# A change to a kernel

A Trainium2 kernel in raw Bass. Each change is traced through the code before it is run; then its result is given, and at the end why.

## The inputs

From the reference program:

~~~python
kernel_name = 'mk_xattn_seq_d4_seqx_r8_5ddb6a'
~~~

The reference program's inputs, by name, type and shape:

~~~text
x: float32 [16, 128, 256]
ctx_2048: float32 [16, 128, 256]
mask_BxS2_ik0: int32 [16, 128]
mask_1x1xSxS2_fc1: float32 [1, 1, 128, 128]
mask_Bx1xSxS2_ff1: float32 [16, 1, 128, 128]
L0_xattn_Wq: float32 [128, 128]
L0_xattn_Wk: float32 [128, 128]
L0_xattn_Wv: float32 [128, 128]
L0_xattn_Wo: float32 [128, 128]
L0_xattn_ln_q_g: float32 [128]
L0_xattn_ln_q_b: float32 [128]
L0_xattn_ln_kv_g: float32 [128]
L0_xattn_ln_kv_b: float32 [128]
L0_xattn_ffn_ln_g: float32 [128]
L0_xattn_ffn_ln_b: float32 [128]
L0_xattn_W1: float32 [128, 256]
L0_xattn_b1: float32 [256]
L0_xattn_W2: float32 [256, 128]
L0_xattn_b2: float32 [128]
L1_xattn_q_w: float32 [256, 256]
L1_xattn_q_b: float32 [256]
L1_xattn_kv_w: float32 [256, 512]
L1_xattn_kv_b: float32 [512]
L1_xattn_out_w: float32 [256, 256]
L1_xattn_out_b: float32 [256]
L1_xattn_postnorm_w: float32 [256]
L1_xattn_mlp_w1: float32 [256, 1024]
L1_xattn_mlp_b1: float32 [1024]
L1_xattn_mlp_w2: float32 [1024, 256]
L1_xattn_mlp_b2: float32 [256]
L2_xattn_ln1_scale: float32 [256]
L2_xattn_ln1_offset: float32 [256]
L2_xattn_wq1: float32 [256, 2048]
L2_xattn_bq1: float32 [2048]
L2_xattn_wk1: float32 [256, 2048]
L2_xattn_bk1: float32 [2048]
L2_xattn_wv1: float32 [256, 2048]
L2_xattn_bv1: float32 [2048]
L2_xattn_wo1: float32 [2048, 256]
L2_xattn_bo1: float32 [256]
L2_xattn_bias_k1: float32 [1, 1, 16, 128]
L2_xattn_bias_v1: float32 [1, 1, 16, 128]
L2_xattn_ln2_scale: float32 [256]
L2_xattn_ln2_offset: float32 [256]
L2_xattn_wq2: float32 [256, 2048]
L2_xattn_bq2: float32 [2048]
L2_xattn_wk2: float32 [256, 2048]
L2_xattn_bk2: float32 [2048]
L2_xattn_wv2: float32 [256, 2048]
L2_xattn_bv2: float32 [2048]
L2_xattn_wo2: float32 [2048, 256]
L2_xattn_bo2: float32 [256]
L2_xattn_bias_k2: float32 [1, 1, 16, 128]
L2_xattn_bias_v2: float32 [1, 1, 16, 128]
L2_xattn_ln_mlp_scale: float32 [256]
L2_xattn_ln_mlp_offset: float32 [256]
L2_xattn_w_fc1: float32 [256, 1024]
L2_xattn_b_fc1: float32 [1024]
L2_xattn_w_fc2: float32 [1024, 256]
L2_xattn_b_fc2: float32 [256]
L3_xattn_ln1_s: float32 [256]
L3_xattn_ln1_b: float32 [256]
L3_xattn_w_qkv: float32 [256, 768]
L3_xattn_b_qkv: float32 [768]
L3_xattn_w_ao: float32 [256, 256]
L3_xattn_b_ao: float32 [256]
L3_xattn_ln2_s: float32 [256]
L3_xattn_ln2_b: float32 [256]
L3_xattn_w_q: float32 [256, 256]
L3_xattn_b_q: float32 [256]
L3_xattn_w_kv: float32 [256, 512]
L3_xattn_b_kv: float32 [512]
L3_xattn_w_co: float32 [256, 256]
L3_xattn_b_co: float32 [256]
L3_xattn_ln3_s: float32 [256]
L3_xattn_ln3_b: float32 [256]
L3_xattn_w1: float32 [256, 1024]
L3_xattn_b1: float32 [1024]
L3_xattn_w2: float32 [1024, 256]
L3_xattn_b2: float32 [256]
~~~

## The kernel

This version passes the check below. Parts that the changes do not touch are left out, as marked.

~~~python
from contextlib import ExitStack
import numpy as np
import concourse.bass as bass
from concourse import mybir
F32 = mybir.dt.float32
F32R = mybir.dt.float32r
BF16 = mybir.dt.bfloat16
I32 = mybir.dt.int32
ALU = mybir.AluOpType
ACT = mybir.ActivationFunctionType
AX = mybir.AxisListType.X
P = 128
B = 16
D = 256
S = 128
H = 16
BANK = 512
SLOT = 32
# ... lines 19 to 24 stand in the diff
    ("l2_bo1", 2),
    ("l2_ln2_g", 2), ("l2_ln2_b", 2), ("l2_bq2", 16), ("l2_bk2", 16), ("l2_bias_k2", 16), ("l2_bias_v2", 16),
    ("l2_bo2", 2),
    ("l2_lnm_g", 2), ("l2_lnm_b", 2), ("l2_b1", 8),
    ("l3_ln1_g", 2), ("l3_ln1_b", 2), ("l3_q_b1", 2), ("l3_k_b1", 2), ("l3_v_b1", 2),
    ("l3_ln2_g", 2), ("l3_ln2_b", 2), ("l3_q_b2", 2), ("l3_k_b2", 2), ("l3_v_b2", 2),
    ("l3_ln3_g", 2), ("l3_ln3_b", 2), ("l3_b1", 8),
]
COL_AT = {}
# ... lines 34 to 41 stand in the diff
    def __init__(self, ap, full, free, jobs):
        self.ap, self.full, self.free, self.jobs = ap, full, free, jobs
    def nth(self, step, job):
        return step * self.jobs + job + 1
class Step:
    def __init__(self, i, k, per):
        self.i, self.k, self.per = i, k, per
        self.n = i * per + k
# ... lines 50 to 79 left out
def clear_semaphores(nc, sems):
    for s in sems:
        nc.gpsimd.sem_clear(s)
    nc.all_engine_barrier()
def load_constants(c):
    nc = c.nc
    loaded, made, shapes_loaded = (c.lasting(n) for n in ("constants_loaded", "constants_made", "shapes_loaded"))
    with nc.Block() as block:
        @block.sync
        def _(sync):
            sync.dma_start(c.shapes[:, :], c.dram["shapes"]).then_inc(shapes_loaded, 16)
            sync.dma_start(c.cols[:, :], c.dram["cols"]).then_inc(loaded, 16)
            sync.dma_start(c.rows[:, :], c.dram["rows"].rearrange("(a n) -> a n", a=1).to_broadcast([P, N_ROWS]))\
                .then_inc(loaded, 16)
            mine = [n for n in WEIGHTS_01 if n.startswith("l0")]
            for name in mine:
                sync.dma_start(c.w[name][:, :, :], c.dram[name]).then_inc(loaded, 16)
            sync.dma_start(c.pos[:, :, :], c.dram["pos"]).then_inc(loaded, 16)
            sync.wait_ge(loaded, 16 * (3 + len(mine)))
        @block.gpsimd
        def _(pool):
            pool.memset(c.ident[:, :], 0.0).then_inc(made, 1)
# ... lines 102 to 115 left out
def load_weights(sync, c, names, loaded):
    for name in names:
        sync.dma_start(c.w[name][:, :, :], c.dram[name]).then_inc(loaded, 16)
def inverse_root(pool, c, chain, at, value, out, eps, n):
    small = c.epsilons[:, 0 if eps == 1e-5 else 1:1 if eps == 1e-5 else 2].unsqueeze(1).to_broadcast([P, n, 1])
    pool.tensor_tensor(out=out, in0=value, in1=small, op=ALU.add).then_inc(chain, 1)
    pool.wait_ge(chain, at + 1)
    return pool.tensor_tensor(out=out, in0=out, in1=c.minus_half[:, 0:n].unsqueeze(2), op=ALU.pow)
def product(pe, out, left, right, start, stop):
    for n, (a, b) in enumerate(((0, 0), (1, 0), (0, 1))):
        last = pe.matmul(out, left[a], right[b], start=(start and n == 0), stop=(stop and n == 2))
    return last
def upper_half(ap):
    return ap.bitcast(BF16)[:, 1::2]
# ... lines 130 to 135 left out
def norm_transposed(c, name, gamma, beta, add=None, ahead_of=None):
    nc = c.nc
    with ExitStack() as ctx:
        def sb(n, shape, dt=F32):
            return ctx.enter_context(nc.sbuf_tensor(f"{name}_{n}", shape, dt))
        sems = []
        def sem(n):
            sems.append(ctx.enter_context(nc.semaphore(f"{name}_{n}")))
            return sems[-1]
        staged = sb("staged", [P, 2, 2, S])
        stats = sb("stats", [P, 2, 6])
        mean_var = sb("mean_var", [P, 2, 2])
        rstd = sb("rstd", [P, 2, 1])
        xn = sb("xn", [P, 2, D])
        psum = [ctx.enter_context(nc.psum_tensor(f"{name}_psum{i}", [P, BANK], F32)) for i in range(4)]
        added = [Bank(psum[i], sem(f"added_full{i}"), sem(f"added_free{i}"), 1) for i in range(2)]
        turned = [Bank(psum[2 + i], sem(f"turned_full{i}"), sem(f"turned_free{i}"), 1) for i in range(2)]
        acc_staged = sem("acc_staged")
        stats_done = sem("stats_done")
        var_done = sem("var_done")
        rstd_done = sem("rstd_done")
        pool_chain = sem("pool_chain")
        xn_done = sem("xn_done")
# ... lines 159 to 173 left out
        block = ctx.enter_context(nc.Block())
        def turn(s):
            return s.i + s.k // 2 + 1
        @block.sync
        def _(sync):
            for bank in added + turned:
                sync.sem_inc(bank.free, 1)
            if ahead_of:
                sync.dma_start(value_rows[:, :, :], c.dram[f"l2_rows{ahead_of}"].rearrange("(a v) n -> a v n", a=1)
                               .to_broadcast([P, 2, H * P])).then_inc(rows_loaded, 16)
                sync.dma_start(wq_T[:, :, :], c.dram[f"l2_wq_T{ahead_of}"]).then_inc(wq_loaded, 16)
# ... lines 185 to 273 left out
            def split(parts, full, done):
                high, low = (part[:, :, :, :].rearrange("p t b s -> p (t b s)") for part in parts)
                dve.tensor_copy(high, full).then_inc(done, 1)
                dve.wait_ge(done, 1)
                dve.tensor_tensor(out=low, in0=full, in1=high.bitcast(F32), op=ALU.subtract).then_inc(done, 1)
# ... lines 279 to 305 left out
def mlp(c, name, w1, b1, w2, func, width, hidden, finish, load_ahead=None):
# ... lines 307 to 311 left out
    with ExitStack() as ctx:
        def sb(n, shape, dt=F32):
            return ctx.enter_context(nc.sbuf_tensor(f"{name}_{n}", shape, dt))
        sems = []
        def sem(n):
            sems.append(ctx.enter_context(nc.semaphore(f"{name}_{n}")))
            return sems[-1]
# ... lines 319 to 321 left out
        psum = [ctx.enter_context(nc.psum_tensor(f"{name}_psum{i}", [P, BANK], F32)) for i in range(8)]
# ... lines 323 to 329 left out
        block = ctx.enter_context(nc.Block())
# ... lines 331 to 346 left out
        def _(pool):
            if not channels:
                with pool.Fori(0, B) as b:
                    pool.tensor_tensor(out=c.x[:, b, :], in0=c.x[:, b, :], in1=c.row(finish), op=ALU.add)\
                        .then_inc(bias_added, 1)
# ... lines 352 to 432 left out
        self.scale = scale
# ... lines 434 to 442 left out
LAYER0 = Narrow("l0", 1, 256, 256, 8, 8.0 ** -0.5, 1, 3, 6, """
    stream0 tail1 stream1 tail2 stream2 score0 stream3 begin0 score1 stream4 score2 score3 tail3 score4
    score5 tail4 begin1 stream5 score6 stream6 score7 begin2 stream7 tail5 stream8 score8 tail6 stream9
    score9 stream10 score10 stream11 score11 score12 stream12 score13 stream13 score14 score15 parts end
    stream14 stream15 turn early0 stream16 early1 early2 blocks""")
# ... lines 448 to 458 left out
def narrow_attention(c, z):
    nc = c.nc
    l0, l1 = z is LAYER0, z is LAYER1
    masked = z.name.startswith("l3")
    cross = z is LAYER3_CROSS
    with ExitStack() as ctx:
        def sb(n, shape, dt=F32):
            return ctx.enter_context(nc.sbuf_tensor(f"{z.name}_{n}", shape, dt))
        sems = []
        def sem(n):
            sems.append(ctx.enter_context(nc.semaphore(f"{z.name}_{n}")))
            return sems[-1]
        QK = sb("QK", [P, 2, z.ct * (z.nq + z.nk)])
        QT = [QK[:, p, 0:z.ct * z.nq].rearrange("p (t q) -> p t q", t=z.ct) for p in range(2)]
        KT = [QK[:, p, z.ct * z.nq:].rearrange("p (t k) -> p t k", t=z.ct) for p in range(2)]
        split = l0 or l1
# ... lines 475 to 482 left out
        V = sb("V", [P, 2, z.kt, H, SLOT])
        neg_max_T = sb("neg_max_T", [P, 2, z.nq], BF16)
        width = z.ct * P
        neg_max = sb("neg_max", [P, z.qt, H])
        neg_max_bf = sb("neg_max_bf", [P, z.qt, P], BF16)
        PT = sb("PT", [P, 3, BANK])
        ctx_den = sb("ctx_den", [P, 4, z.nq])
        rden = sb("rden", [P, z.qt, H, 1])
        ctx_q = sb("ctx_q", [P, z.qt, H, z.dh])
        ctx_T = sb("ctx_T", [P, z.ct, z.nq])
        per = 4 if l0 else 2
        x_T = sb("x_T", [P, per, 4 * P])
        if l0:
            x_in = sb("x_in", [P, 2, 4, P])
# ... lines 497 to 499 left out
            x_in = sb("x_in", [P, 2, D])
# ... lines 501 to 506 left out
            stats = sb("stats", [P, 4, 6])
            mean_var = sb("mean_var", [P, 4, 2])
            rstd = sb("rstd", [P, 4, 1])
            xn = sb("xn", [P, 4, P])
        if l0 or l1:
            r = sb("r", [P, z.qt, width])
            rn = sb("rn", [P, z.qt, width])
            stats_b = sb("stats_b", [P, 2, 6])
            mean_var_b = sb("mean_var_b", [P, 2, 2])
            rstd_b = sb("rstd_b", [P, 2, 1])
# ... lines 517 to 528 left out
        banks = [ctx.enter_context(nc.psum_tensor(f"{z.name}_psum{i}", [P, BANK], F32)) for i in range(8)]
# ... lines 530 to 532 left out
        front = group(0, "front", 2, z.early_jobs + z.score_jobs + 1)
        turned = group(2, "turned", 2, z.turned_jobs)
# ... lines 535 to 544 left out
        set_up = sem("set_up")
        x_loaded = [sem(f"x_loaded{p}") for p in range(2)]
# ... lines 547 to 550 left out
        x_ready = sem("x_ready")
        stats_done = sem("stats_done")
        var_done = sem("var_done")
        rstd_done = sem("rstd_done")
        rstd_part = sem("rstd_part")
        xn_done = sem("xn_done")
# ... lines 557 to 560 left out
        low_ready = sem("low_ready")
# ... lines 562 to 564 left out
        probs_ready = sem("probs_ready")
        rden_done = sem("rden_done")
        stats_b_done = sem("stats_b_done")
        var_b_done = sem("var_b_done")
        rstd_b_part = sem("rstd_b_part")
        rstd_b_done = sem("rstd_b_done")
        rn_done = sem("rn_done")
        ctx.callback(clear_semaphores, nc, sems)
        block = ctx.enter_context(nc.Block())
# ... lines 574 to 578 left out
        def run(eng, stages):
            def period(early_step, score_step, stream_step, tail_step):
                for entry in z.schedule:
                    stage = entry.rstrip("0123456789")
                    step = {"begin": early_step, "early": early_step, "blocks": early_step,
                            "stream": stream_step, "tail": tail_step}.get(stage, score_step)
                    if stage in stages and step is not None:
                        stages[stage](step, int(entry[len(stage):] or 0))
            pipelined4(eng, B, per, period)
        N_JOB = z.early_jobs + z.score_jobs
        T, Q_JOB, K_JOB, V_JOBS = 0, (2 if l1 else 1), 1, ([3, 4] if l1 else [2])
        TURN = list(range(1, 1 + z.qt))
        CTX_T = z.qt + 1
        OUT = CTX_T + 1
# ... lines 593 to 708 left out
                    pool.tensor_tensor(out=x, in0=n, in1=c.pair("l0_q_g"), op=ALU.mult).then_inc(scaled, 1)
                    pool.wait_ge(scaled, b.n + 1)
                    pool.tensor_tensor(out=x, in0=x, in1=c.pair("l0_q_b"), op=ALU.add).then_inc(ln_done, 1)
# ... lines 712 to 741 left out
            def score(b, j):
                if masked:
                    bk, k = F(z.early_jobs + j)
                    pool.wait_ge(bk.free, bk.nth(b.n, k) + 1)
                    p = b.k % 2 if cross else 0
                    pool.tensor_tensor(out=by_head(s_biased[:, j % 2, :]), in0=by_head(s_masked[:, j % 2, :]),
                                       in1=all_heads(mask_add[:, p, 0, :]), op=ALU.add).then_inc(s_ready, 1)
            def tail(b, m):
                if TAIL and m == OUT:
                    pool.wait_ge(var_b_done, b.n + 1)
                    n = z.qt
                    inverse_root(pool, c, rstd_b_part, b.n, mean_var_b[:, 0:n, 1:2], rstd_b[:, 0:n, :],
                                 1e-5 if l0 else 1e-6, n).then_inc(rstd_b_done, 1)
# ... lines 755 to 855 left out
            def turn(b, _):
                bk, k = F(N_JOB)
                pe.wait_ge(max_done, b.times(3, 3))
                pe.wait_ge(bk.free, bk.nth(b.n, k))
                for q in range(z.qt):
                    last = pe.transpose(bk.ap[:, :].bitcast(BF16)[:, q * P:(q + 1) * P], neg_max_bf[:, q, :],
                                        c.ident_bf[:, :])
                last.then_inc(bk.full, 1)
# ... lines 864 to 1046 left out
        def _(dve):
# ... lines 1048 to 1098 left out
            def score(b, j):
# ... lines 1100 to 1126 left out
            def turn(b, _):
                bk, k = F(N_JOB)
                dve.wait_ge(bk.full, bk.nth(b.n, k))
                dve.tensor_copy(neg_max_T[:, b.k % 2, :], bk.ap[:, :].bitcast(BF16)[:, 0:z.nq]).then_inc(bk.free, 1)
            def shift(b, n):
# ... lines 1132 to 1135 left out
                if n >= 2:
                    dve.wait_ge(probs_ready, b.times(4, n - 1))
                dve.tensor_tensor(out=t_shifted[:, n % 2, :], in0=t_masked[:, n % 3, :], in1=bk.ap[:, :],
                                  op=ALU.add).then_inc(bk.free, 1)
            def stream(b, n):
                if masked:
                    if n < z.turned_jobs:
# ... lines 1143 to 1145 left out
                        dve.tensor_tensor(out=by_head(t_masked[:, n % 3, :]), in0=by_head(bk.ap[:, :]),
                                          in1=all_heads(mask_mul[:, p, 1, :]), op=ALU.mult).then_inc(bk.free, 1)
# ... lines 1148 to 1155 left out
            def tail(b, m):
                p = b.k % 2
                bk, k = K(m)
                if m in TURN:
                    q = m - TURN[0]
                    dve.wait_ge(bk.full, bk.nth(b.n, k))
                    slots = bk.ap[:, :].rearrange("p (h s) -> p h s", h=H)
                    dve.reciprocal(rden[:, q, :, :], slots[:, :, z.dh:z.dh + 1]).then_inc(rden_done, 1)
                    dve.wait_ge(rden_done, b.times(z.qt, q + 1))
                    dve.tensor_tensor(out=ctx_q[:, q, :, :], in0=slots[:, :, 0:z.dh],
                                      in1=rden[:, q, :, :].to_broadcast([P, H, z.dh]), op=ALU.mult).then_inc(bk.free, 1)
                elif m == OUT:
# ... lines 1168 to 1181 left out
                    if l0:
                        for q in range(z.qt):
                            last = dve.bn_stats(stats_b[:, q, :], r[:, q, :])
                        last.then_inc(stats_b_done, 1)
                        dve.wait_ge(stats_b_done, b.n + 1)
# ... lines 1187 to 1189 left out
                        last.then_inc(var_b_done, 1)
                        dve.wait_ge(rstd_b_done, b.n + 1)
# ... lines 1192 to 1195 left out
                    else:
                        dve.tensor_tensor_reduce(out=rn[:, 0, :], in0=r[:, 0, :], in1=r[:, 0, :], scale=1.0 / D,
                                                 scalar=0.0, op0=ALU.mult, op1=ALU.add,
                                                 accum_out=mean_var_b[:, 0, 1:2]).then_inc(var_b_done, 1)
                        dve.wait_ge(rstd_b_done, b.n + 1)
                        dve.tensor_scalar(out=rn[:, 0, :], in0=r[:, 0, :], scalar1=rstd_b[:, 0, :], scalar2=None,
# ... lines 1202 to 1207 stand in the diff
    T = G * S
    scale = float(P) ** -0.5
    steps = H * G
    with ExitStack() as ctx:
        def sb(n, shape, dt=F32):
            return ctx.enter_context(nc.sbuf_tensor(f"l2h{a}_{n}", shape, dt))
        sems = []
        def sem(n):
            sems.append(ctx.enter_context(nc.semaphore(f"l2h{a}_{n}")))
            return sems[-1]
# ... lines 1218 to 1220 left out
        V = sb("V", [P, 2, G, P + 1])
# ... lines 1222 to 1227 left out
        PT = sb("PT", [P, T])
        den = sb("den", [P, G])
        rden = sb("rden", [P, G])
        ctx_q = sb("ctx_q", [P, G, P])
        ctx_T = sb("ctx_T", [P, T])
# ... lines 1233 to 1235 left out
        banks = [ctx.enter_context(nc.psum_tensor(f"l2h{a}_psum{i}", [P, BANK], F32)) for i in range(8)]
        def bank(n, what, jobs):
            return Bank(banks[n], sem(f"{what}_full"), sem(f"{what}_free"), jobs)
# ... lines 1239 to 1246 left out
        set_up = sem("set_up")
# ... lines 1248 to 1251 left out
        low_ready = sem("low_ready")
        ctx_low_ready = sem("ctx_low_ready")
        probs_ready = sem("probs_ready")
        den_done = sem("den_done")
        ctx.callback(clear_semaphores, nc, sems)
        block = ctx.enter_context(nc.Block())
# ... lines 1258 to 1261 left out
        def _(sync):
# ... lines 1263 to 1265 left out
            def load(h, p):
                sync.dma_start(weights[:, p, :, :], c.dram[f"l2_heads{a}"][h].rearrange("w p n -> p w n"))\
                    .then_inc(weights_loaded[p], 16)
# ... lines 1269 to 1275 left out
        def _(pool):
            pool.memset(shift[:, :], 0.0).then_inc(set_up, 1)
            pool.memset(V[:, :, :, P:P + 1], 1.0).then_inc(set_up, 1)
# ... lines 1279 to 1301 left out
        def _(pe):
# ... lines 1303 to 1319 left out
            def values(s):
                g = s.k % G
                pe.wait_ge(v_bank.free, s.n + 1)
                for i in range(G):
                    for t in range(2):
                        last = pe.matmul(v_bank.ap[:, i * P:(i + 1) * P], c.ctx_T[:, t, g * G + i, :],
                                         front_w(s, 2)[:, t, :], start=(t == 0), stop=(t == 1))
                last.then_inc(v_bank.full, 1)
# ... lines 1328 to 1400 left out
        def _(act):
# ... lines 1402 to 1409 left out
            def q_or_k(s, which):
# ... lines 1411 to 1413 left out
                act.activation(dst, bk.ap[:, :], ACT.Identity, bias=vector(s, which),
                               scale=1.0).then_inc(bk.free, 1)
# ... lines 1416 to 1422 left out
            def context(s):
                act.wait_ge(pv_bank[0].full, pv_bank[0].nth(s.n, 1))
                act.activation(ctx_T_parts[0][:, :], pv_bank[0].ap[:, :], ACT.Identity, bias=vector(s, 3), scale=1.0)
                act.activation(ctx_T[:, :], pv_bank[0].ap[:, :], ACT.Identity, bias=vector(s, 3), scale=1.0)\
                    .then_inc(pv_bank[0].free, 1)
# ... lines 1428 to 1440 left out
        def _(dve):
            dve.wait_ge(set_up, 2)
            def values(s):
                dve.wait_ge(v_bank.full, s.n + 1)
                bias = c.value_bias[:, bass.ds(head(s) * P, P)].unsqueeze(1).to_broadcast([P, G, P])
                dve.tensor_tensor(out=V[:, s.k % 2, :, 0:P], in0=v_bank.ap[:, :].rearrange("p (i d) -> p i d", i=G),
                                  in1=bias, op=ALU.add).then_inc(v_bank.free, 1)
            def maxima(s):
# ... lines 1449 to 1459 left out
                dve.scalar_tensor_tensor(out=shift[:, G:2 * G], in0=max_all[:, :], scalar=-1.0, in1=shift[:, 0:G],
                                         op0=ALU.mult, op1=ALU.subtract).then_inc(max_done, 1)
# ... lines 1462 to 1471 left out
            def context(s):
                p = s.k % 2
                dve.wait_ge(extra_ready, s.n + 1)
                for j, bk in enumerate(pv_bank):
# ... lines 1476 to 1478 left out
                    dve.tensor_tensor(out=den[:, two].unsqueeze(2), in0=extra_prob[:, p, two].unsqueeze(2),
                                      in1=pv[:, :, P:P + 1], op=ALU.add).then_inc(den_done, 1)
                    dve.wait_ge(den_done, s.times(4, 2 * j + 1))
                    dve.reciprocal(rden[:, two], den[:, two]).then_inc(den_done, 1)
# ... lines 1483 to 1486 left out
            def output(s, t):
# ... lines 1488 to 1490 left out
                dve.tensor_tensor(out=acc, in0=acc, in1=o_bank[t].ap[:, :], op=ALU.add).then_inc(o_bank[t].free, 1)
# ... lines 1492 to 1503 left out
def build(nc, dram, out):
    c = Chip()
    c.nc, c.dram, c.out = nc, dram, out
    with ExitStack() as ctx:
        def sb(n, shape, dt=F32):
            return ctx.enter_context(nc.sbuf_tensor(n, shape, dt))
        c.x_flat = sb("x", [P, B * D])
        c.x = c.x_flat[:, :].rearrange("p (b d) -> p b d", b=B)
        c.nT_flat = sb("nT", [P, 2 * B * S])
        c.nT = c.nT_flat[:, :].rearrange("p (t b s) -> p t b s", t=2, b=B)
        c.acc_flat = sb("acc", [P, 2 * B * S])
        c.acc = c.acc_flat[:, :].rearrange("p (t b s) -> p t b s", t=2, b=B)
        c.cols = sb("cols", [P, N_COLS])
        c.rows = sb("rows", [P, N_ROWS])
        c.ident = sb("ident", [P, P])
# ... lines 1519 to 1530 left out
        c.select16 = c.select[:, 0:H]
        c.select4 = c.select[:, H:H + 4]
        def col(name, t):
            at, n = COL_AT[name]
# ... lines 1535 to 1546 stand in the diff
        c.l2_loaded = c.lasting("l2_loaded")
        c.l3_loaded = c.lasting("l3_weights_loaded")
        def load_layer2(sync):
            load_weights(sync, c, WEIGHTS_2, c.l2_loaded)
            for t in range(2):
                tile = dram["ctx_T"][:, t * P:(t + 1) * P, :].rearrange("b p s -> p b s")
                sync.dma_start(c.ctx_T[:, t, :, :], tile).then_inc(c.l2_loaded, 16)
        with ExitStack() as early:
            for name in WEIGHTS_01:
                c.w[name] = early.enter_context(nc.sbuf_tensor(name, list(WEIGHTS_01[name]), F32))
# ... lines 1557 to 1563 stand in the diff
                c.w[name] = ctx.enter_context(nc.sbuf_tensor(name, list(WEIGHTS_2[name]), F32, side="right"))
            c.ctx_T_flat = ctx.enter_context(nc.sbuf_tensor("ctx_T_all", [P, 2 * B * S], F32, side="right"))
            c.ctx_T = c.ctx_T_flat[:, :].rearrange("p (t b s) -> p t b s", t=2, b=B)
            mlp(c, "l1_mlp", c.w["l1_w1"], "l1_b1", c.w["l1_w2"], ACT.Gelu_apprx_tanh, D, FF, "l1_b2", load_layer2)
        with ExitStack() as late:
            with ExitStack() as two:
                shape = [P, 2, B, S]
# ... lines 1571 to 1573 left out
                c.value_bias = two.enter_context(nc.sbuf_tensor("value_bias", [P, H * P], F32))
                for a in (1, 2):
                    norm_transposed(c, f"l2_norm{a}", f"l2_ln{a}_g", f"l2_ln{a}_b",
                                    add="l2_bo1" if a == 2 else None, ahead_of=a)
# ... lines 1578 to 1593 left out
LAYER1_WEIGHTS = [name for name in WEIGHTS_01 if name.startswith("l1")]
# ... lines 1595 to 1600 left out
def positions():
    pos = np.arange(2 * P, dtype=np.float32)[:, None]
# ... lines 1603 to 1607 left out
def laid_out(i):
# ... lines 1609 to 1611 left out
    a["ctx_T"] = g["ctx_2048"].transpose(0, 2, 1)
    a["mask"] = g["mask_BxS2_ik0"]
    a["mask_T"] = g["mask_BxS2_ik0"].T
    m = g["mask_1x1xSxS2_fc1"][0, 0]
# ... lines 1616 to 1621 stand in the diff
    kv_b = g["L1_xattn_kv_b"].reshape(D, 2)
# ... lines 1623 to 1629 stand in the diff
        "l2_w1": g["L2_xattn_w_fc1"], "l2_w2": g["L2_xattn_w_fc2"],
        "l3_wq": qkv[:, 0:D], "l3_wk": qkv[:, D:2 * D], "l3_wv": qkv[:, 2 * D:], "l3_wao": g["L3_xattn_w_ao"],
        "l3_wqc": g["L3_xattn_w_q"], "l3_wkc": kvc[:, 0:D], "l3_wvc": kvc[:, D:], "l3_wco": g["L3_xattn_w_co"],
        "l3_w1": g["L3_xattn_w1"], "l3_w2": g["L3_xattn_w2"],
    }
# ... lines 1635 to 1640 stand in the diff
        "l1_b1": g["L1_xattn_mlp_b1"],
        "l2_lnm_g": g["L2_xattn_ln_mlp_scale"], "l2_lnm_b": g["L2_xattn_ln_mlp_offset"], "l2_b1": g["L2_xattn_b_fc1"],
        "l3_ln1_g": g["L3_xattn_ln1_s"], "l3_ln1_b": g["L3_xattn_ln1_b"],
        "l3_q_b1": b_qkv[0:D], "l3_k_b1": b_qkv[D:2 * D], "l3_v_b1": b_qkv[2 * D:],
# ... lines 1645 to 1648 left out
    for n in (1, 2):
        vec[f"l2_ln{n}_g"] = g[f"L2_xattn_ln{n}_scale"]
        vec[f"l2_ln{n}_b"] = g[f"L2_xattn_ln{n}_offset"]
        for v in ("bq", "bk", "bias_k", "bias_v", "bo"):
            vec[f"l2_{v}{n}"] = g[f"L2_xattn_{v}{n}"].reshape(-1)
        a[f"l2_wq_T{n}"] = g[f"L2_xattn_wq{n}"].reshape(D, H, P).transpose(2, 1, 0)
        a[f"l2_rows{n}"] = np.stack([g[f"L2_xattn_{v}{n}"].reshape(-1) for v in ("bv", "bias_v")])
        by_head = [g[f"L2_xattn_w{v}{n}"].reshape(2, P, H, P).transpose(2, 1, 0, 3).reshape(H, P, D) for v in "qkv"]
# ... lines 1657 to 1664 stand in the diff
    a["rows"] = np.concatenate([rows[name] for name in ROWS])
    pe = positions().reshape(2, P, P).transpose(1, 0, 2)
    a["pos"] = np.concatenate([pe, pe], 1)
    p, h = np.arange(P)[:, None], np.arange(H)[None, :]
# ... lines 1669 to 1672 left out
def kernel(**inputs):
# ... lines 1674 to 1677 left out
    dram = {k: nc.dram_tensor(f"in_{k}", v.shape, mybir.dt.from_np(v.dtype), kind="ExternalInput").ap()
# ... lines 1679 to 1683 left out
~~~

## The check

Each version is built for the chip and then run in the instruction-level simulator with its race detector on. The run must end, and the outputs must be finite and agree with the reference within bounds. A version can fail by a data race, a semaphore race, a deadlock, NaN or inf, wrong values, a read of memory that it has not written, or a refusal by the build. The simulator fills memory that was never written with NaN and refuses most reads of bytes that still belong to an earlier tile.

## Change 1, to the kernel above

~~~diff
--- before.py
+++ after.py
@@ -19,6 +19,7 @@
 FF = 1024
 NEG = -1.0e30
 COLUMNS = [
+    ("l0_q_g", 1), ("l0_q_b", 1), ("l0_kv_g", 1), ("l0_kv_b", 1),
     ("l0_ffn_g", 1), ("l0_ffn_b", 1), ("l0_b1", 2), ("l0_b2", 1),
     ("l1_q_b", 2), ("l1_k_b", 2), ("l1_v_b", 2), ("l1_post", 2), ("l1_b1", 8),
     ("l2_ln1_g", 2), ("l2_ln1_b", 2), ("l2_bq1", 16), ("l2_bk1", 16), ("l2_bias_k1", 16), ("l2_bias_v1", 16),
@@ -34,8 +35,8 @@
 for _name, _n in COLUMNS:
     COL_AT[_name] = (sum(n for _, n in COLUMNS[:len(COL_AT)]), _n)
 N_COLS = sum(n for _, n in COLUMNS)
-ROWS = ["l0_q_g", "l0_kv_g", "l0_q_b", "l0_kv_b", "l1_out_b", "l1_b2", "l2_b2", "l3_ao_b", "l3_co_b", "l3_b2"]
-ROW_LEN = {n: (S if n.startswith("l0") else D) for n in ROWS}
+ROWS = ["l1_out_b", "l1_b2", "l2_b2", "l3_ao_b", "l3_co_b", "l3_b2"]
+ROW_LEN = {n: D for n in ROWS}
 ROW_AT = {n: sum(ROW_LEN[m] for m in ROWS[:i]) for i, n in enumerate(ROWS)}
 N_ROWS = sum(ROW_LEN.values())
 class Bank:
@@ -1202,6 +1203,429 @@
                                           op0=ALU.mult).then_inc(rn_done, 1)
             run(dve, {"begin": begin, "early": early, "blocks": blocks, "score": score, "parts": parts,
                                           "turn": turn, "stream": stream, "tail": tail})
+class Ring:
+    def __init__(self, banks, full, free, order):
+        self.banks, self.full, self.free = banks, full, free
+        self.place = {job: n for n, job in enumerate(order)}
+    def __call__(self, *job):
+        n = self.place[job]
+        i = n % len(self.banks)
+        return self.banks[i], self.full[i], self.free[i], n // len(self.banks)
+class Plan:
+    def __init__(self, text, behind):
+        self.behind = behind
+        self.entries = []
+        for entry in text.split():
+            stage = entry.rstrip("0123456789")
+            self.entries.append((stage, int(entry[len(stage):] or 0)))
+        last = max(behind.values())
+        self.steps = [(stage, at - behind[stage], n) for at in range(B + last) for stage, n in self.entries
+                      if 0 <= at - behind[stage] < B]
+    def order(self, *stages):
+        return [step for step in self.steps if step[0] in stages]
+    def run(self, stages):
+        for stage, b, n in self.steps:
+            if stage in stages:
+                stages[stage](b, n)
+PLAN0 = Plan("""
+    begin0 score0 score1 late score2 stream0 rest score3 stream1 tail1 score4 stream2 begin1 score5 stream3 tail2
+    early0 score6 stream4 score7 stream5 values0 tail3 score8 stream6 early1 score9 stream7 tail4 score10 stream8
+    early2 stage score11 stream9 values1 context0 begin2 score12 stream10 tail5 score13 stream11 augment score14
+    stream12 score15 stream13 values2 turn tail6 stream14 stream15
+    """, {"begin": 0, "early": 1, "stage": 1, "augment": 1, "score": 2, "turn": 2, "stream": 3, "values": 3,
+          "context": 3, "late": 4, "rest": 4, "tail": 4})
+def attention0(c):
+    nc = c.nc
+    z = "l0"
+    plan = PLAN0
+    scale = 8.0 ** -0.5
+    ROWS_A_HEAD = 25
+    with ExitStack() as ctx:
+        def sb(n, shape, dt=F32):
+            return ctx.enter_context(nc.sbuf_tensor(f"{z}_{n}", shape, dt))
+        sems = []
+        def sem(n):
+            sems.append(ctx.enter_context(nc.semaphore(f"{z}_{n}")))
+            return sems[-1]
+        x_in = sb("x_in", [P, 2, 4, P])
+        stats = sb("stats", [P, 4, 6])
+        mean_var = sb("mean_var", [P, 4, 2])
+        rstd = sb("rstd", [P, 4, 1])
+        xn = sb("xn", [P, 4, P])
+        x_T = sb("x_T", [P, 4, 4 * P])
+        QK = sb("QK", [P, 2, 2, 256])
+        QK_parts = sb("QK_parts", [P, 2, 4, 256], F32R)
+        heads = sb("heads", [P, 3, 4, 2, 256], F32R)
+        V = sb("V", [P, 3, 2, H, SLOT])
+        neg_max = sb("neg_max", [P, 2, 2, H])
+        neg_max_T = sb("neg_max_T", [H, 2, 256], F32R)
+        PT = sb("PT", [P, 8, BANK])
+        ctx_den = sb("ctx_den", [P, 4, 256])
+        rden = sb("rden", [P, 2, H, 1])
+        ctx_q = sb("ctx_q", [P, 2, H, 8])
+        ctx_T = sb("ctx_T", [P, 256])
+        stats_b = sb("stats_b", [P, 2, 6])
+        mean_var_b = sb("mean_var_b", [P, 2, 2])
+        rstd_b = sb("rstd_b", [P, 2, 1])
+        rn = sb("rn", [P, 2, P])
+        bounce = nc.dram_tensor(f"{z}_bounce", (2, 4, 3, 32, 512), F32).ap()
+        banks = [ctx.enter_context(nc.psum_tensor(f"{z}_psum{i}", [P, BANK], F32)) for i in range(8)]
+        def ring(at, n, what, *stages):
+            return Ring(banks[at:at + n], [sem(f"{what}{i}_full") for i in range(n)],
+                        [sem(f"{what}{i}_free") for i in range(n)], plan.order(*stages))
+        front = ring(0, 2, "front", "early", "score", "turn")
+        turned = ring(2, 2, "turned", "stream")
+        back = ring(6, 2, "back", "tail")
+        context_free = [sem(f"context{i}_free") for i in range(2)]
+        set_up = sem("set_up")
+        x_loaded = [sem(f"x_loaded{p}") for p in range(2)]
+        x_ready = sem("x_ready")
+        stats_done = sem("stats_done")
+        var_done = sem("var_done")
+        rstd_part = sem("rstd_part")
+        rstd_done = sem("rstd_done")
+        xn_done = sem("xn_done")
+        low_ready = sem("low_ready")
+        staged = sem("staged")
+        heads_loaded = [sem(f"heads_loaded{p}") for p in range(2)]
+        max_loaded = [sem(f"max_loaded{p}") for p in range(2)]
+        probs_ready = sem("probs_ready")
+        values_done = sem("values_done")
+        rden_done = sem("rden_done")
+        stats_b_done = sem("stats_b_done")
+        var_b_done = sem("var_b_done")
+        rstd_b_part = sem("rstd_b_part")
+        rstd_b_done = sem("rstd_b_done")
+        ctx.callback(clear_semaphores, nc, sems)
+        block = ctx.enter_context(nc.Block())
+        T, QK_JOB, V_JOB = ("early", 0), ("early", 1), ("early", 2)
+        TURN, CTX_T, OUT, STATS, RN = (1, 2), 3, 4, 5, 6
+        def of_front(b, job):
+            return front(job[0], b, job[1])
+        def head_rows(j, n=ROWS_A_HEAD):
+            return slice(j * 32, j * 32 + n)
+        @block.sync
+        def _(sync):
+            def load(b):
+                p = b % 2
+                sync.dma_start(x_in[:, p, 0:2, :], c.dram["x_T"][b].rearrange("(t p) s -> p t s", p=P))\
+                    .then_inc(x_loaded[p], 16)
+                sync.dma_start(x_in[:, p, 2:4, :], c.dram["ctx_T"][b].rearrange("(t p) s -> p t s", p=P))\
+                    .then_inc(x_loaded[p], 16)
+            for b in range(2):
+                load(b)
+            load_weights(sync, c, LAYER1_WEIGHTS, c.l1_loaded)
+            def begin(b, part):
+                if part == 2 and b + 2 < B:
+                    sync.wait_ge(xn_done, b + 1)
+                    load(b + 2)
+            def stage(b, _):
+                p = b % 2
+                _, _, free, k = of_front(b, QK_JOB)
+                sync.wait_ge(free, k + 1)
+                sync.wait_ge(low_ready, b + 1)
+                if b >= 2:
+                    sync.wait_ge(heads_loaded[p], 64 * (b // 2))
+                for part, at, kinds in ((0, 0, (1, 2)), (1, 0, (0,)), (1, 256, (2,)), (2, 0, (1,)), (2, 256, (3,))):
+                    width = 256 * len(kinds)
+                    sync.dma_start(bounce[p, :, part, :, at:at + width],
+                                   QK_parts[:, p, kinds[0]:kinds[0] + len(kinds), :].bitcast(F32)).then_inc(staged, 16)
+            def augment(b, _):
+                p = b % 2
+                if b == 0:
+                    sync.wait_ge(set_up, 3)
+                sync.wait_ge(staged, 80 * (b + 1))
+                if b >= 3:
+                    _, full, _, k = turned("stream", b - 3, 15)
+                    sync.wait_ge(full, k + 1)
+                for j in range(4):
+                    sync.dma_start(heads[j * 32:j * 32 + 24, b % 3, :, :, :].bitcast(F32),
+                                   bounce[p, j].rearrange("w (d g) (k n) -> (w d) g k n", g=4, k=2))\
+                        .then_inc(heads_loaded[p], 16)
+            def turn(b, _):
+                p = b % 2
+                _, _, free, k = front("turn", b, 0)
+                sync.wait_ge(free, k + 1)
+                for j in range(4):
+                    sync.dma_start(heads[j * 32 + 24:j * 32 + 25, b % 3, :, 0, :].bitcast(F32),
+                                   neg_max_T[j * 4:j * 4 + 4, p, :].bitcast(F32)).then_inc(max_loaded[p], 16)
+            plan.run({"begin": begin, "stage": stage, "augment": augment, "turn": turn})
+        @block.gpsimd
+        def _(pool):
+            pool.memset(V[:, :, :, :, :], 0.0).then_inc(set_up, 1)
+            pool.memset(heads[:, :, :, :, :].bitcast(F32), 1.0).then_inc(set_up, 1)
+            pool.wait_ge(set_up, 2)
+            pool.memset(V[:, :, :, :, 8:9], 1.0).then_inc(set_up, 1)
+            def begin(b, part):
+                p = b % 2
+                if part == 0:
+                    pool.wait_ge(x_loaded[p], 32 * (b // 2 + 1))
+                    pool.tensor_tensor(out=x_in[:, p, :, :], in0=x_in[:, p, :, :], in1=c.pos[:, :, :], op=ALU.add)\
+                        .then_inc(x_ready, 1)
+                if part == 1:
+                    pool.wait_ge(var_done, b + 1)
+                    inverse_root(pool, c, rstd_part, b, mean_var[:, :, 1:2], rstd[:, :, :], 1e-5, 4)\
+                        .then_inc(rstd_done, 1)
+                if part == 2:
+                    pool.wait_ge(rstd_done, b + 1)
+                    if b >= 1:
+                        _, full, _, k = of_front(b - 1, T)
+                        pool.wait_ge(full, k + 1)
+                    for t in range(4):
+                        last = pool.tensor_scalar(out=xn[:, t, :], in0=x_in[:, p, t, :], scalar1=mean_var[:, t, 0:1],
+                                                  scalar2=rstd[:, t, :], op0=ALU.subtract, op1=ALU.mult)
+                    last.then_inc(xn_done, 1)
+            def early(b, job):
+                p = b % 2
+                if job == 1:
+                    _, _, free, k = of_front(b, QK_JOB)
+                    pool.wait_ge(free, k + 1)
+                    pool.tensor_tensor(out=QK_parts[:, p, 0::3, :], in0=QK[:, p, :, :],
+                                       in1=QK_parts[:, p, 1:3, :].bitcast(F32), op=ALU.subtract).then_inc(low_ready, 1)
+            def tail(b, m):
+                if m == STATS:
+                    pool.wait_ge(var_b_done, b + 1)
+                    inverse_root(pool, c, rstd_b_part, b, mean_var_b[:, :, 1:2], rstd_b[:, :, :], 1e-5, 2)\
+                        .then_inc(rstd_b_done, 1)
+            plan.run({"begin": begin, "early": early, "tail": tail})
+        @block.tensor
+        def _(pe):
+            pe.wait_ge(set_up, 3)
+            def early(b, job):
+                bank, full, free, k = front("early", b, job)
+                x = x_T[:, b % 4, :]
+                if job == 0:
+                    pe.wait_ge(xn_done, b + 1)
+                    if k:
+                        pe.wait_ge(free, k)
+                    for t in range(4):
+                        last = pe.transpose(bank[:, t * P:(t + 1) * P], xn[:, t, :], c.ident[:, :])
+                elif job == 1:
+                    _, _, x_free, x_k = of_front(b, T)
+                    pe.wait_ge(x_free, x_k + 1)
+                    if k:
+                        pe.wait_ge(free, k)
+                    pe.matmul(bank[:, 0:256], c.w["l0_wq"][:, 0, :], x[:, 0:256], start=True, stop=True)
+                    last = pe.matmul(bank[:, 256:512], c.w["l0_wk"][:, 0, :], x[:, 256:512], start=True, stop=True)
+                else:
+                    if k:
+                        pe.wait_ge(free, k)
+                    for t in range(2):
+                        last = pe.matmul(bank[:, t * P:(t + 1) * P], x[:, (2 + t) * P:(3 + t) * P],
+                                         c.w["l0_wv"][:, 0, :], start=True, stop=True)
+                last.then_inc(full, 1)
+            def score(b, s):
+                q, pair, j = s // 8, s % 8 // 4, s % 4
+                bank, full, free, k = front("score", b, s)
+                if s == 0:
+                    pe.wait_ge(heads_loaded[b % 2], 64 * (b // 2 + 1))
+                if k:
+                    pe.wait_ge(free, k)
+                for i in range(2):
+                    g = pair * 2 + i
+                    last = pe.matmul(bank[:, i * 256:(i + 1) * 256],
+                                     upper_half(heads[head_rows(j, 8), b % 3, g, 0, q * P:(q + 1) * P]),
+                                     upper_half(heads[head_rows(j, 8), b % 3, g, 1, :]), start=True, stop=True)
+                last.then_inc(full, 1)
+            def turn(b, _):
+                bank, full, free, k = front("turn", b, 0)
+                for s in (14, 15):
+                    _, _, max_free, max_k = front("score", b, s)
+                    pe.wait_ge(max_free, max_k + 1)
+                if k:
+                    pe.wait_ge(free, k)
+                for q in range(2):
+                    last = pe.transpose(bank[0:H, q * P:(q + 1) * P], neg_max[:, b % 2, q, :], c.ident[:, :])
+                last.then_inc(full, 1)
+            def stream(b, n):
+                g, j = n // 4, n % 4
+                bank, full, _, _ = turned("stream", b, n)
+                if n == 0:
+                    pe.wait_ge(max_loaded[b % 2], 64 * (b // 2 + 1))
+                if 16 * b + n >= 2:
+                    pe.wait_ge(probs_ready, 16 * b + n - 1)
+                for t in range(2):
+                    last = pe.matmul(bank[:, t * 256:(t + 1) * 256], heads[head_rows(j), b % 3, g, 1, t * P:(t + 1) * P],
+                                     heads[head_rows(j), b % 3, g, 0, :], start=True, stop=True)
+                last.then_inc(full, 1)
+            def values(b, g):
+                bank, at = banks[4 + g // 2], g % 2 * 256
+                if g == 0:
+                    _, _, v_free, v_k = of_front(b, V_JOB)
+                    pe.wait_ge(v_free, v_k + 1)
+                if g % 2 == 0 and b:
+                    pe.wait_ge(context_free[g // 2], b)
+                pe.wait_ge(probs_ready, b * 16 + 4 * g + 4)
+                for t in range(2):
+                    for j in range(4):
+                        last = pe.matmul(bank[j * SLOT:(j + 1) * SLOT, at:at + 256], V[:, b % 3, t, j * 4 + g, :],
+                                         PT[:, (4 * g + j) % 8, t * 256:(t + 1) * 256], start=(t == 0), stop=(t == 1))
+                last.then_inc(values_done, 1)
+            def late(b, _):
+                values(b, 3)
+            def tail(b, m):
+                bank, full, free, k = back("tail", b, m)
+                if m == TURN[0]:
+                    for i in range(2):
+                        pe.wait_ge(context_free[i], b + 1)
+                if m == CTX_T:
+                    for q in TURN:
+                        _, _, q_free, q_k = back("tail", b, q)
+                        pe.wait_ge(q_free, q_k + 1)
+                if m in (OUT, STATS, RN):
+                    _, _, before, before_k = back("tail", b, m - 1)
+                    pe.wait_ge(before, before_k + 1)
+                if k:
+                    pe.wait_ge(free, k)
+                if m in TURN:
+                    q = m - TURN[0]
+                    for g in range(4):
+                        last = pe.transpose(bank[:, g * P:(g + 1) * P], ctx_den[:, g, q * P:(q + 1) * P], c.ident[:, :])
+                elif m == CTX_T:
+                    for q in range(2):
+                        last = pe.transpose(bank[:, q * P:(q + 1) * P], ctx_q[:, q, :, :].rearrange("p h d -> p (h d)"),
+                                            c.ident[:, :])
+                elif m == OUT:
+                    last = pe.matmul(bank[:, 0:256], c.w["l0_wo"][:, 0, :], ctx_T[:, :], start=True, stop=True)
+                elif m == STATS:
+                    for q in range(2):
+                        last = pe.transpose(bank[:, q * P:(q + 1) * P],
+                                            c.acc_flat[:, b * 256 + q * P:b * 256 + (q + 1) * P], c.ident[:, :])
+                else:
+                    for q in range(2):
+                        last = pe.transpose(bank[:, q * P:(q + 1) * P], rn[:, q, :], c.ident[:, :])
+                last.then_inc(full, 1)
+            plan.run({"early": early, "score": score, "turn": turn, "stream": stream, "values": values, "late": late,
+                      "tail": tail})
+        @block.scalar
+        def _(act):
+            def early(b, job):
+                p = b % 2
+                bank, full, free, k = front("early", b, job)
+                if job == 0:
+                    act.wait_ge(full, k + 1)
+                    if b >= 4:
+                        _, _, out_free, out_k = back("tail", b - 4, OUT)
+                        act.wait_ge(out_free, out_k + 1)
+                    act.activation(x_T[:, b % 4, 0:256], bank[:, 0:256], ACT.Identity,
+                                   bias=c.col("l0_q_b", 0), scale=c.col("l0_q_g", 0))
+                    act.activation(x_T[:, b % 4, 256:512], bank[:, 256:512], ACT.Identity,
+                                   bias=c.col("l0_kv_b", 0), scale=c.col("l0_kv_g", 0)).then_inc(free, 1)
+                if job == 1:
+                    act.wait_ge(full, k + 1)
+                    if b >= 2:
+                        act.wait_ge(staged, 80 * (b - 1))
+                    both = bank[:, :].rearrange("p (w n) -> p w n", w=2)
+                    act.activation(QK_parts[:, p, 1:3, :], both, ACT.Copy)
+                    act.activation(QK[:, p, :, :], both, ACT.Copy).then_inc(free, 1)
+            def turn(b, _):
+                p = b % 2
+                bank, full, free, k = front("turn", b, 0)
+                act.wait_ge(full, k + 1)
+                if b >= 2:
+                    act.wait_ge(max_loaded[p], 64 * (b // 2))
+                act.activation(neg_max_T[:, p, :], bank[0:H, 0:256], ACT.Copy).then_inc(free, 1)
+            def stream(b, n):
+                g = n // 4
+                bank, full, _, k = turned("stream", b, n)
+                act.wait_ge(full, k + 1)
+                if b * 4 + g >= 2:
+                    act.wait_ge(values_done, b * 4 + g - 1)
+                act.activation(PT[:, n % 8, :], bank[:, :], ACT.Exp, scale=scale).then_inc(probs_ready, 1)
+            def context(b, i):
+                act.wait_ge(values_done, 4 * b + 2 * i + 2)
+                if b:
+                    for q in TURN:
+                        _, q_full, _, q_k = back("tail", b - 1, q)
+                        act.wait_ge(q_full, q_k + 1)
+                act.activation(ctx_den[:, 2 * i:2 * i + 2, :].rearrange("p g q -> p (g q)"), banks[4 + i][:, :],
+                               ACT.Copy).then_inc(context_free[i], 1)
+            def tail(b, m):
+                bank, full, free, k = back("tail", b, m)
+                if m == CTX_T:
+                    act.wait_ge(full, k + 1)
+                    if b:
+                        _, out_full, _, out_k = back("tail", b - 1, OUT)
+                        act.wait_ge(out_full, out_k + 1)
+                    act.activation(ctx_T[:, :], bank[:, 0:256], ACT.Copy).then_inc(free, 1)
+                if m == RN:
+                    act.wait_ge(full, k + 1)
+                    act.activation(c.nT_flat[:, b * 256:(b + 1) * 256], bank[:, 0:256], ACT.Identity,
+                                   bias=c.col("l0_ffn_b", 0), scale=c.col("l0_ffn_g", 0)).then_inc(free, 1)
+            def rest(b, _):
+                context(b, 1)
+            plan.run({"early": early, "turn": turn, "stream": stream, "context": context, "rest": rest, "tail": tail})
+        @block.vector
+        def _(dve):
+            dve.wait_ge(set_up, 3)
+            def begin(b, part):
+                p = b % 2
+                if part == 1:
+                    dve.wait_ge(x_ready, b + 1)
+                    for t in range(4):
+                        last = dve.bn_stats(stats[:, t, :], x_in[:, p, t, :])
+                    last.then_inc(stats_done, 1)
+                    dve.wait_ge(stats_done, b + 1)
+                    if b:
+                        dve.wait_ge(xn_done, b)
+                    for t in range(4):
+                        last = dve.bn_aggr(mean_var[:, t, :], stats[:, t, :])
+                    last.then_inc(var_done, 1)
+            def early(b, job):
+                bank, full, free, k = front("early", b, job)
+                if job == 2:
+                    dve.wait_ge(full, k + 1)
+                    if b >= 3:
+                        dve.wait_ge(values_done, 4 * (b - 2))
+                    for t in range(2):
+                        last = dve.tensor_copy(V[:, b % 3, t, :, 0:8],
+                                               bank[:, t * P:(t + 1) * P].rearrange("p (h d) -> p h d", h=H))
+                    last.then_inc(free, 1)
+            def score(b, s):
+                q, pair, j = s // 8, s % 8 // 4, s % 4
+                bank, full, free, k = front("score", b, s)
+                dve.wait_ge(full, k + 1)
+                h = j * 4 + pair * 2
+                dve.tensor_reduce(neg_max[:, b % 2, q, h:h + 2], bank[:, :].rearrange("p (h k) -> p h k", h=2), AX,
+                                  ALU.max, negate=True).then_inc(free, 1)
+            def tail(b, m):
+                bank, full, free, k = back("tail", b, m)
+                if m in TURN:
+                    q = m - TURN[0]
+                    dve.wait_ge(full, k + 1)
+                    slots = bank[:, :].rearrange("p (h s) -> p h s", h=H)
+                    dve.reciprocal(rden[:, q, :, :], slots[:, :, 8:9]).then_inc(rden_done, 1)
+                    dve.wait_ge(rden_done, 2 * b + q + 1)
+                    if b:
+                        _, turned_full, _, turned_k = back("tail", b - 1, CTX_T)
+                        dve.wait_ge(turned_full, turned_k + 1)
+                    dve.tensor_tensor(out=ctx_q[:, q, :, :], in0=slots[:, :, 0:8],
+                                      in1=rden[:, q, :, :].to_broadcast([P, H, 8]), op=ALU.mult).then_inc(free, 1)
+                elif m == OUT:
+                    dve.wait_ge(full, k + 1)
+                    dve.tensor_tensor(out=c.acc_flat[:, b * 256:(b + 1) * 256], in0=x_T[:, b % 4, 0:256],
+                                      in1=bank[:, 0:256], op=ALU.add).then_inc(free, 1)
+                elif m == STATS:
+                    dve.wait_ge(full, k + 1)
+                    for q in range(2):
+                        last = dve.bn_stats(stats_b[:, q, :], bank[:, q * P:(q + 1) * P])
+                    last.then_inc(stats_b_done, 1)
+                    dve.wait_ge(stats_b_done, b + 1)
+                    for q in range(2):
+                        last = dve.bn_aggr(mean_var_b[:, q, :], stats_b[:, q, :])
+                    last.then_inc(var_b_done, 1)
+                elif m == RN:
+                    bank, full, free, k = back("tail", b, STATS)
+                    dve.wait_ge(rstd_b_done, b + 1)
+                    if b:
+                        _, rn_full, _, rn_k = back("tail", b - 1, RN)
+                        dve.wait_ge(rn_full, rn_k + 1)
+                    for q in range(2):
+                        last = dve.tensor_scalar(out=rn[:, q, :], in0=bank[:, q * P:(q + 1) * P],
+                                                 scalar1=mean_var_b[:, q, 0:1], scalar2=rstd_b[:, q, :],
+                                                 op0=ALU.subtract, op1=ALU.mult)
+                    last.then_inc(free, 1)
+            plan.run({"begin": begin, "early": early, "score": score, "tail": tail})
 def wide_heads(c, a):
     nc = c.nc
     G = 4
@@ -1535,12 +1959,9 @@
             return c.cols[:, at + t:at + t + 1]
         def row(name):
             return c.rows[:, ROW_AT[name]:ROW_AT[name] + ROW_LEN[name]]
-        def pair(name):
-            return c.rows[:, ROW_AT[name]:ROW_AT[name] + 2 * S].rearrange("p (s c) -> p s c", s=2).unsqueeze(2)\
-                .to_broadcast([P, 2, 2, S])
         def head_mask(dim):
             return c.shapes[:, 0:H] if dim == 8 else c.shapes[:, H:2 * H]
-        c.col, c.row, c.pair, c.head_mask = col, row, pair, head_mask
+        c.col, c.row, c.head_mask = col, row, head_mask
         c.w = {}
         c.lasting = lambda n: ctx.enter_context(nc.semaphore(n))
         c.l1_loaded = c.lasting("l1_weights_loaded")
@@ -1557,7 +1978,7 @@
             with nc.sbuf_tensor("pos", [P, 4, P], F32) as pos:
                 c.pos = pos
                 load_constants(c)
-                narrow_attention(c, LAYER0)
+                attention0(c)
             mlp(c, "l0_mlp", c.w["l0_w1"], "l0_b1", c.w["l0_w2"], ACT.Gelu, P, 2 * P, "channels")
             narrow_attention(c, LAYER1)
             for name in WEIGHTS_2:
@@ -1616,6 +2037,8 @@
     a["self_mask"] = np.stack([m, m.T])
     m = g["mask_Bx1xSxS2_ff1"][:, 0]
     a["cross_mask"] = np.stack([m, m.transpose(0, 2, 1)], 1)
+    def by_dim(w):
+        return w.reshape(P, 4, 4, 8).transpose(0, 1, 3, 2).reshape(P, P)
     def tiles(w):
         return w.reshape(-1, P, w.shape[1]).transpose(1, 0, 2)
     kv_w = g["L1_xattn_kv_w"].reshape(D, D, 2)
@@ -1623,7 +2046,8 @@
     qkv, kvc = g["L3_xattn_w_qkv"], g["L3_xattn_w_kv"]
     b_qkv, b_kvc = g["L3_xattn_b_qkv"], g["L3_xattn_b_kv"]
     w = {
-        "l0_wq": g["L0_xattn_Wq"], "l0_wk": g["L0_xattn_Wk"], "l0_wv": g["L0_xattn_Wv"], "l0_wo": g["L0_xattn_Wo"],
+        "l0_wq": by_dim(g["L0_xattn_Wq"]), "l0_wk": by_dim(g["L0_xattn_Wk"]), "l0_wv": g["L0_xattn_Wv"],
+        "l0_wo": g["L0_xattn_Wo"].reshape(4, 4, 8, P).transpose(1, 0, 2, 3).reshape(P, P),
         "l0_w1": g["L0_xattn_W1"], "l0_w2": g["L0_xattn_W2"],
         "l1_wq": g["L1_xattn_q_w"], "l1_wk": kv_w[:, :, 0], "l1_wv": kv_w[:, :, 1], "l1_wo": g["L1_xattn_out_w"],
         "l1_w1": g["L1_xattn_mlp_w1"], "l1_w2": g["L1_xattn_mlp_w2"],
@@ -1635,6 +2059,8 @@
     for name, x in w.items():
         a[name] = tiles(x)
     vec = {
+        "l0_q_g": g["L0_xattn_ln_q_g"], "l0_q_b": g["L0_xattn_ln_q_b"],
+        "l0_kv_g": g["L0_xattn_ln_kv_g"], "l0_kv_b": g["L0_xattn_ln_kv_b"],
         "l0_ffn_g": g["L0_xattn_ffn_ln_g"], "l0_ffn_b": g["L0_xattn_ffn_ln_b"], "l0_b1": g["L0_xattn_b1"],
         "l0_b2": g["L0_xattn_b2"],
         "l1_q_b": g["L1_xattn_q_b"], "l1_k_b": kv_b[:, 0], "l1_v_b": kv_b[:, 1], "l1_post": g["L1_xattn_postnorm_w"],
@@ -1657,8 +2083,6 @@
         a[f"l2_heads{n}"] = np.stack(by_head + [g[f"L2_xattn_wo{n}"].reshape(H, P, D)], 1)
     a["cols"] = np.concatenate([vec[name].reshape(n, P) for name, n in COLUMNS]).T
     rows = {
-        "l0_q_g": g["L0_xattn_ln_q_g"], "l0_kv_g": g["L0_xattn_ln_kv_g"],
-        "l0_q_b": g["L0_xattn_ln_q_b"], "l0_kv_b": g["L0_xattn_ln_kv_b"],
         "l1_out_b": g["L1_xattn_out_b"], "l1_b2": g["L1_xattn_mlp_b2"], "l2_b2": g["L2_xattn_b_fc2"],
         "l3_ao_b": g["L3_xattn_b_ao"], "l3_co_b": g["L3_xattn_b_co"], "l3_b2": g["L3_xattn_b2"],
     }
~~~

### Trace

1. Diff hunks, in order.
 - `COLUMNS` gains four one-column entries. `ROWS` loses the four l0 names and `ROW_LEN` becomes `D`.
 - New `Ring`, `Plan`, `PLAN0` and `attention0`: SBUF buffers, a DRAM `bounce`, banks 0-1 front, 2-3 turned, 4-5 context, 6-7 back, and semaphores.
 - `c.pair` goes. `attention0(c)` replaces `narrow_attention(c, LAYER0)`.
 - Host side: `by_dim` on Wq and Wk, reordered Wo, `vec` entries in place of `rows`.

2. Constants. `a["cols"]` is built from `COLUMNS` and `vec`, and both gain the four names (128 values, one column each). `rows` and `ROWS` lose the same names. The visible `c.pair` use sits in layer-0 code of `narrow_attention`, which is no longer called with LAYER0. Space: heads 24576, PT 16384, V 12288, x_T 8192, QK_parts 8192 and the rest come to about 90 KB. Against the 48 KB of x, nT and acc plus weights and constants this leaves ample room under 208 KiB.

3. Layout. `by_dim` sends head (a, g), dim d to column a*32+d*4+g. `bounce[p, j]` is [3, 32, 512], and `"w (d g) (k n) -> (w d) g k n"` gives [24, 4, 2, 256], with w stride 16384 = 8 x 2048, so (w d) merges. QK_parts kinds: 1 and 2 are high Q and K; `0::3` selects 0 and 3, low Q and low K. The staged pairs are (Qh, Kh), (Ql, Kh), (Qh, Kl): the three-term product in 24 rows. Row 24 holds neg max on the Q side and the memset 1.0 on the K side, since `augment` writes only 24 rows and `turn` writes only k=0. Heads j*4+g match in `neg_max` (`h = j*4 + pair*2`) and in `V[..., j*4 + g, :]`. After the tail transposes the head order is g*4+j, which `transpose(1, 0, 2, 3)` of Wo matches.

4. DMA shapes. Stage writes [4, 32, 512] from [128, 2, 256], and the max rows write [1, 4, 256] from [4, 256]. Element counts agree (65536, 1024) and so does order. Partitions are dim 0 on each SBUF side. Whether the builder wants equal shapes is not shown, and the Trainium skill does not say. This stays a residual risk.

5. Are shared DMA counters met by the wrong increments? `staged`: stage(b) adds 80, and augment(b) waits for 80*(b+1) on the same sync queue before stage(b+1) is issued, so at b=0 it is 80, at b=7 it is 640 and at b=15 it is 1280, each exact. `heads_loaded[p]`: stage(b+2) waits `64 * (b // 2)` for its own index before augment(b+2) can add. `max_loaded[p]`: sync turn(b+2) needs ACT's free, and ACT first waits 64 per earlier same-parity batch. `x_loaded[p]`: load(b+2) follows `xn_done`, whose chain consumed load b. The skill's DMA page warns about two in-flight DMAs on one count; here no later batch is in flight under an earlier wait.

6. Heads reuse. augment(3) overwrites slot 0 and waits stream(0, 15) full. By then PE has finished score(0) and every stream of batch 0, because the skill's TensorE page says matmuls complete in program order. The first write, b=0, waits set_up 3, after the memset. turn(b) follows augment(b) on sync. Score reads only rows 0-7, so the row 24 DMA does not overlap it.

7. QK and QK_parts. ACT at b>=2 waits staged 80*(b-1), which implies low_ready of b-2, so the Pool reads are done. Pool and sync wait on the QK bank's free, which the second activation increments; the PSUM page calls ScalarE's queue strict FIFO. DRAM `bounce[p]` is guarded by the `heads_loaded` wait.

8. Front ring. Ring order is plan order, the same order in which PE issues. Each job frees once: early0, early1 and turn by ACT, early2 and scores by DVE. Turn also waits scores 14 and 15, and DVE does earlier scores before them. Row tiles share a bank only across jobs, and the second waits for free, so two row tiles never write one bank together. Turned banks: stream n waits probs_ready 16b+n-1, so n-2 has been read.

9. Values. Order is values0, 1, 2 in one period and late (3) in the next, ahead of the next values0, so `values_done` runs 4b+1 to 4b+4. PT slot n%8 at g waits values_done 4b+g-1, freeing group g-2: stream8 needs values0, placed earlier; stream12 needs values1, placed earlier; the next batch's stream4 needs late, placed before stream0. V slot b%3 waits 4*(b-2). Could open accumulations clear one another? The four j groups are in different quadrants, and g odd starts after g even finished in that bank, so the zero region clears nothing still open.

10. Context and tail. context(b, i) waits 4b+2i+2 and the previous TURN fulls; values g even waits `context_free >= b`. The back ring has six jobs per batch on banks 6 and 7 alternately. STATS is not freed in its own branch. Is a free missing? The RN branch of DVE rebinds to the STATS bank and increments that free, and PE's RN waits exactly it. RN itself is freed by ACT. Each job frees once.

11. Small buffers. ctx_q waits the CTX_T full of b-1, ctx_T the OUT full, rn the RN full, x_T (four deep) the OUT free of b-4, xn the T full of b-1, mean_var `xn_done`. `rden_done` reaches 2b+q+1, and one increment comes per q. `inverse_root` is called with at=b, one chain increment per call.

12. Deadlock. At period `at`: sync begin2 needs Pool begin2(at), which needs DVE begin1(at) and PE early0(at-1), both earlier in the plan. stage(at-1) needs early1; augment waits stream(at-4, 15), from the previous period. turn(at-2) needs PE turn. Stream(at-3) uses the max rows of the previous period. DVE tail6 needs Pool tail5, whose earlier begin2 is already satisfiable. The drain ends at at=19 with late, rest and tail of b=15. No cycle appears.

13. Operands. DVE sums take one PSUM input each, Pool touches SBUF only, row starts are 0/32/64/96 as the skill permits, and the longest matmul has N=256. Slot columns 9-31 of V are zeroed, so the transposes see finite data.

14. Weighing. No fault was found in the printed lines. The riskiest new access is the DMA into `heads` three batches later, closed by `sync.wait_ge(full, k + 1)` on stream(b-3, 15). What remains is a builder refusal of an unequal-shape DMA. The forecast is a pass.

Verdict before the run: it passes the check (chance of passing: 80 in 100).

### Result

The version passed the check. It also gave the right result on a Trainium2 chip.

## Why change 1 passed

A near version deadlocked:

~~~text
DeadlockException: Deadlock detected!
simulate(): machine quiescent with 15 timeline(s) still parked — deadlock:
  Core 0: PE waits for ACT, ACT waits for PE.
  The program has branches, so an instruction said to be still to come may never run.
  Core 0: PE is stuck at I-997 (EventSemaphore, just before kernel.py:1483): l0_context0_free (Sem118) is 0 and must be >= 1. ACT I-3774 (Activation, kerne
~~~

From that version to this one:

~~~diff
--- before.py
+++ after.py
@@ -1229,10 +1229,10 @@
                 stages[stage](b, n)
 PLAN0 = Plan("""
-    begin0 score0 score1 late score2 stream0 context1 score3 stream1 tail1 score4 stream2 begin1 score5 stream3 tail2
+    begin0 score0 score1 late score2 stream0 rest score3 stream1 tail1 score4 stream2 begin1 score5 stream3 tail2
     early0 score6 stream4 score7 stream5 values0 tail3 score8 stream6 early1 score9 stream7 tail4 score10 stream8
     early2 stage score11 stream9 values1 context0 begin2 score12 stream10 tail5 score13 stream11 augment score14
     stream12 score15 stream13 values2 turn tail6 stream14 stream15
     """, {"begin": 0, "early": 1, "stage": 1, "augment": 1, "score": 2, "turn": 2, "stream": 3, "values": 3,
-          "late": 4, "context": 4, "tail": 4})
+          "context": 3, "late": 4, "rest": 4, "tail": 4})
 def attention0(c):
     nc = c.nc
@@ -1553,5 +1553,7 @@
                     act.activation(c.nT_flat[:, b * 256:(b + 1) * 256], bank[:, 0:256], ACT.Identity,
                                    bias=c.col("l0_ffn_b", 0), scale=c.col("l0_ffn_g", 0)).then_inc(free, 1)
-            plan.run({"early": early, "turn": turn, "stream": stream, "context": context, "tail": tail})
+            def rest(b, _):
+                context(b, 1)
+            plan.run({"early": early, "turn": turn, "stream": stream, "context": context, "rest": rest, "tail": tail})
         @block.vector
         def _(dve):
~~~

The near version breaks in the order of `context` and its waiters. On PE, `tail(b, 1)` waits `pe.wait_ge(context_free[i], b + 1)` for both banks. ACT alone raises those counts, so each increment must stand in its queue before any stream that PE can issue only past that wait.

The passing plan has `"context": 3` and `rest` at 4. `context0` of batch 0 runs in period 3, after `values1`; `rest` runs in period 4, after `late` and `stream0` and ahead of `tail1`. Both counts reach 1 without PE passing `tail1`.

In the near version all context entries lay 4 behind, so `context0` of batch 0 kept its late place in period 4. There PE reaches `tail1` of batch 0 just after `stream1` of batch 1 and needs `context_free[0]` at 1. ACT first meets `stream2` of batch 1, whose `full` comes from PE after `tail1`. That is the cycle, and the message agrees: "l0_context0_free (Sem118) is 0 and must be >= 1", PE against ACT. The printed message is cut before it shows what ACT waits for; the plan order makes `stream2` of batch 1 the first entry there that cannot go on. The rule comes from the code: each engine's `plan.run` is issued in plan order. `values0` of batch 1 needs the same count later in that period.

The trace in hindsight. The forecast was right, though step 12, which decided it, never walked ACT's `context` and `rest` against PE's `context_free` waits, the one cycle a near version shows. Step 9 gives the value counts correctly and step 10 the `context_free` wait of `values`, but neither quotes the wait for b + 1 in `tail`, on which the near version stuck, or places the context entries in the plan. Rechecked: staged 80, 640, 1280; `values_done` 4b+1 to 4b+4; 65536 elements for the two-kind staging copy; last period 19. The result settles step 4's open doubt: the builder takes the unequal-shape DMAs. Step 2's use of `c.pair` and its room for weights and constants rested partly on left-out lines.

To carry over. When stages of several engines are driven from one plan with per-stage period offsets, list each engine's own sequence for one period and check that every increment stands before any instruction that needs its waiter to have passed.
